# A change to a kernel

A Trainium2 kernel in Tile. Each change is traced through the code before it is run; then its result is given, and at the end why.

## The inputs

The reference program's inputs, by name, type and shape:

~~~text
L0_attn_x: float32 [2, 4096, 256]
L0_attn_time_mix_r: float32 [1, 1, 256]
L0_attn_time_mix_k: float32 [1, 1, 256]
L0_attn_time_mix_v: float32 [1, 1, 256]
L0_attn_W_r: float32 [256, 256]
L0_attn_W_k: float32 [256, 256]
L0_attn_W_v: float32 [256, 256]
L0_attn_W_o: float32 [256, 256]
L0_attn_time_decay: float32 [16, 16]
L0_attn_time_first: float32 [16, 16]
L0_attn_ln_gamma: float32 [256]
L0_attn_ln_beta: float32 [256]
L0_ffn_wqkv: float32 [2, 256, 1536]
L0_ffn_q_scale: float32 [2, 64]
L0_ffn_k_scale: float32 [2, 64]
L0_ffn_wo: float32 [2, 512, 256]
L0_ffn_ln_g: float32 [2, 256]
L0_ffn_ln_b: float32 [2, 256]
L0_ffn_w1: float32 [2, 256, 1364]
L0_ffn_b1: float32 [2, 1364]
L0_ffn_w2: float32 [2, 682, 256]
L0_ffn_b2: float32 [2, 256]
~~~

## The kernel

This version passes the check below.

~~~python
from contextlib import ExitStack
import numpy as np
import concourse.bass as bass
import concourse.tile as tile
from concourse import mybir
from concourse._compat import with_exitstack
F32 = mybir.dt.float32
AF = mybir.ActivationFunctionType
ALU = mybir.AluOpType
AX = mybir.AxisListType
PSUM = bass.MemoryType.PSUM
P = 128
B, S, D = 2, 4096, 256
H_A, HD_A = 16, 16
L, HEADS, DH, W = 2, 8, 64, 128
INNER = HEADS * DH
HID = 682
NM = 6
HC = 114
T = 512
NW = T // P
NB = S // T
LN_EPS = 1e-5
NEG = -1e38
MASKED = -3e38
@with_exitstack
def kernel_body(ctx: ExitStack, tc: tile.TileContext, a: dict, out: bass.AP):
    nc = tc.nc
    const = ctx.enter_context(tc.tile_pool(name="const", bufs=1))
    dram = ctx.enter_context(tc.tile_pool(name="dram", bufs=1, space=bass.MemoryType.DRAM))
    mats = const.tile([P, 4, P], F32, tag="mats", name="mats")
    nc.sync.dma_start(out=mats, in_=a["c_mats"])
    ident, gmat, shmat, edge = (mats[:, i, :] for i in range(4))
    mhalf = const.tile([P, 16], F32, tag="mhalf", name="mhalf")
    nc.gpsimd.memset(mhalf, -0.5)
    x1d = [
        [dram.tile([P, NW, D], F32, tag=f"x1d_{b}_{c}", name=f"x1d_{b}_{c}") for c in range(NB)]
        for b in range(B)
    ]
    def rsqrt_of(dst, var, n, eps, op):
        nc.gpsimd.tensor_scalar(dst, var, eps, None, op)
        nc.gpsimd.tensor_tensor(dst, dst, mhalf[:, :n], ALU.pow)
    def layernorm(pool, src, dst):
        mv = pool.tile([P, NW, 2], F32, tag="ln_mv", name="ln_mv")
        for w in range(NW):
            st = pool.tile([P, 6], F32, tag="ln_st", name="ln_st", bufs=4)
            nc.vector.bn_stats(st, src[:, w, :])
            nc.vector.bn_aggr(mv[:, w, :], st)
        rs = pool.tile([P, NW], F32, tag="ln_rs", name="ln_rs")
        rsqrt_of(rs, mv[:, :, 1], NW, LN_EPS, ALU.add)
        for w in range(NW):
            nc.vector.tensor_scalar(
                dst[:, w, :], src[:, w, :], mv[:, w, 0:1], rs[:, w : w + 1], ALU.subtract, ALU.mult
            )
    with ExitStack() as rctx:
        wp = rctx.enter_context(tc.tile_pool(name="r_w", bufs=1))
        xp = rctx.enter_context(tc.tile_pool(name="r_x", bufs=NB + 2))
        zp = rctx.enter_context(tc.tile_pool(name="r_z", bufs=NB + 1))
        tp = rctx.enter_context(tc.tile_pool(name="r_t", bufs=2))
        sp = rctx.enter_context(tc.tile_pool(name="r_s", bufs=2))
        ps_t = rctx.enter_context(tc.tile_pool(name="r_ps_t", bufs=2, space=PSUM))
        ps_m = rctx.enter_context(tc.tile_pool(name="r_ps_m", bufs=6, space=PSUM))
        vec = wp.tile([P, 7, 2], F32, tag="vec", name="vec")
        nc.sync.dma_start(out=vec, in_=a["p_rwkv"])
        wraw = wp.tile([P, 3, 2, D], F32, tag="wraw", name="wraw")
        nc.sync.dma_start(out=wraw, in_=a["w_rkv"])
        wot = wp.tile([P, 2, D], F32, tag="wot", name="wot")
        nc.sync.dma_start(out=wot, in_=a["w_ot"])
        omt = wp.tile([P, 3, 2], F32, tag="omt", name="omt")
        nc.vector.tensor_scalar(omt, vec[:, 0:3, :], -1.0, 1.0, ALU.mult, ALU.add)
        wnow = wp.tile([P, 3, 2, D], F32, tag="wnow", name="wnow")
        wold = wp.tile([P, 3, 2, D], F32, tag="wold", name="wold")
        for j in range(3):
            for i in range(2):
                nc.vector.tensor_scalar(
                    wnow[:, j, i, :], wraw[:, j, i, :], vec[:, j, i : i + 1], None, ALU.mult
                )
                nc.vector.tensor_scalar(
                    wold[:, j, i, :], wraw[:, j, i, :], omt[:, j, i : i + 1], None, ALU.mult
                )
        wdec = wp.tile([P, 2], F32, tag="wdec", name="wdec")
        nc.scalar.activation(wdec, vec[:, 3, :], AF.Exp)
        nc.vector.tensor_scalar(wdec, wdec, -1.0, None, ALU.mult)
        ufst = vec[:, 4, :]
        gam = vec[:, 5, :]
        bet = vec[:, 6, :]
        def project(b, c, xT_prev):
            x = xp.tile([P, NW, D], F32, tag="x", name="x")
            nc.sync.dma_start(
                out=x, in_=a["x"][b, c * T : (c + 1) * T, :].rearrange("(w p) d -> p w d", p=P)
            )
            xh = tp.tile([P, NW, D], F32, tag="xh", name="xh", bufs=1)
            layernorm(sp, x, xh)
            xT = tp.tile([P, 2, T + 1], F32, tag="xT", name="xT")
            if xT_prev is None:
                nc.gpsimd.memset(xT[:, :, 0:1], 0.0)
            else:
                nc.gpsimd.tensor_copy(xT[:, :, 0:1], xT_prev[:, :, T : T + 1])
            for i in range(2):
                pt = ps_t.tile([P, T], F32, tag="pt", name="pt")
                for w in range(NW):
                    nc.tensor.transpose(
                        pt[:, w * P : (w + 1) * P], xh[:, w, i * P : (i + 1) * P], ident
                    )
                nc.vector.tensor_copy(xT[:, i, 1 : T + 1], pt)
            rkv = []
            for j, tag in ((1, "k"), (2, "v"), (0, "r")):
                dst = tp.tile([P, 2, T], F32, tag=tag, name=tag)
                for o in range(2):
                    pm = ps_m.tile([P, T], F32, tag="pm", name="pm")
                    n = 0
                    for i in range(2):
                        for wt, off in ((wnow, 1), (wold, 0)):
                            nc.tensor.matmul(
                                pm,
                                wt[:, j, i, o * P : (o + 1) * P],
                                xT[:, i, off : off + T],
                                start=(n == 0),
                                stop=(n == 3),
                            )
                            n += 1
                    nc.scalar.copy(dst[:, o, :], pm)
                rkv.append(dst)
            return x, xT, rkv
        def recur(c, rkv, carry, stats):
            k, v, r = rkv
            m_p, s_p, b_p, a_p = carry
            m = tp.tile([P, 2, T + 1], F32, tag="m", name="m")
            s = tp.tile([P, 2, T], F32, tag="s", name="s")
            bb = tp.tile([P, 2, T + 1], F32, tag="bb", name="bb")
            aa = tp.tile([P, 2, T + 1], F32, tag="aa", name="aa")
            for tl, prev, init in ((m, m_p, NEG), (bb, b_p, NEG), (aa, a_p, 0.0)):
                if prev is None:
                    nc.gpsimd.memset(tl[:, :, 0:1], init)
                else:
                    nc.gpsimd.tensor_copy(tl[:, :, 0:1], prev[:, :, T : T + 1])
            g = tp.tile([P, 2, T], F32, tag="t1", name="g")
            e = tp.tile([P, 2, T], F32, tag="t2", name="e")
            for h in range(2):
                nc.vector.tensor_tensor_scan(
                    m[:, h, 1:],
                    wdec[:, h : h + 1].to_broadcast([P, T]),
                    k[:, h, :],
                    m[:, h, 0:1],
                    ALU.add,
                    ALU.max,
                )
                nc.vector.scalar_tensor_tensor(
                    g[:, h, :], m[:, h, :T], wdec[:, h : h + 1], m[:, h, 1:], ALU.add, ALU.subtract
                )
            nc.gpsimd.tensor_tensor(e, k, m[:, :, 1:], ALU.subtract)
            nc.scalar.activation(g, g, AF.Exp)
            nc.scalar.activation(e, e, AF.Exp)
            for h in range(2):
                nc.vector.tensor_tensor_scan(
                    s[:, h, :],
                    g[:, h, :],
                    e[:, h, :],
                    0.0 if s_p is None else s_p[:, h, T - 1 : T],
                    ALU.mult,
                    ALU.add,
                )
            nc.scalar.activation(bb[:, :, 1:], s, AF.Ln)
            nc.vector.tensor_tensor(bb[:, :, 1:], bb[:, :, 1:], m[:, :, 1:], ALU.add)
            cc = tp.tile([P, 2, T], F32, tag="t1", name="cc")
            dd = tp.tile([P, 2, T], F32, tag="t2", name="dd")
            for h in range(2):
                nc.vector.scalar_tensor_tensor(
                    dd[:, h, :], bb[:, h, :T], wdec[:, h : h + 1], k[:, h, :], ALU.add, ALU.subtract
                )
            nc.vector.tensor_scalar(cc, dd, 0.0, None, ALU.min)
            nc.vector.tensor_scalar(dd, dd, 0.0, None, ALU.max)
            nc.scalar.activation(cc, cc, AF.Exp)
            nc.scalar.activation(dd, dd, AF.Exp, scale=-1.0)
            nc.vector.tensor_tensor(dd, dd, v, ALU.mult)
            for h in range(2):
                nc.vector.tensor_tensor_scan(
                    aa[:, h, 1:], cc[:, h, :], dd[:, h, :], aa[:, h, 0:1], ALU.mult, ALU.add
                )
            s1 = tp.tile([P, 2, T], F32, tag="t1", name="s1")
            s2 = tp.tile([P, 2, T], F32, tag="t2", name="s2")
            for h in range(2):
                nc.vector.scalar_tensor_tensor(
                    s2[:, h, :], k[:, h, :], ufst[:, h : h + 1], bb[:, h, :T], ALU.add, ALU.subtract
                )
            nc.scalar.activation(s1, s2, AF.Sigmoid, scale=-1.0)
            nc.scalar.activation(s2, s2, AF.Sigmoid)
            nc.scalar.activation(r, r, AF.Sigmoid)
            nc.gpsimd.tensor_tensor(s2, s2, v, ALU.mult)
            nc.vector.tensor_tensor(s1, s1, aa[:, :, :T], ALU.mult)
            nc.vector.tensor_tensor(s1, s1, s2, ALU.add)
            z = zp.tile([P, 2, T], F32, tag="z", name="z")
            nc.vector.tensor_tensor(z, s1, r, ALU.mult)
            for h in range(2):
                nc.vector.bn_stats(stats[:, h, c, :], z[:, h, :])
            return z, (m, s, bb, aa)
        for b in range(B):
            stats = sp.tile([P, 2, NB, 6], F32, tag="stats", name="stats")
            carry = (None, None, None, None)
            xs, zs = [], []
            x, xT, rkv = project(b, 0, None)
            for c in range(NB):
                xs.append(x)
                this = rkv
                if c + 1 < NB:
                    x, xT, rkv = project(b, c + 1, xT)
                z, carry = recur(c, this, carry, stats)
                zs.append(z)
            mv = sp.tile([P, 2, 2], F32, tag="mv", name="mv")
            for h in range(2):
                nc.vector.bn_aggr(mv[:, h, :], stats[:, h, :, :].rearrange("p c s -> p (c s)"))
            mean, var = mv[:, :, 0], mv[:, :, 1]
            gp = ps_t.tile([P, T], F32, tag="pt", name="gp")
            nc.tensor.matmul(gp[:, 0:2], gmat, mean, start=True, stop=True)
            gm = sp.tile([P, 2], F32, tag="gm", name="gm")
            nc.vector.tensor_copy(gm, gp[:, 0:2])
            dm = sp.tile([P, 2], F32, tag="dm", name="dm")
            nc.vector.tensor_tensor(dm, mean, gm, ALU.subtract)
            nc.vector.tensor_tensor(dm, dm, dm, ALU.mult)
            nc.vector.tensor_tensor(dm, dm, var, ALU.add)
            gv = ps_t.tile([P, T], F32, tag="pt", name="gv")
            nc.tensor.matmul(gv[:, 0:2], gmat, dm, start=True, stop=True)
            sc = sp.tile([P, 2], F32, tag="sc", name="sc")
            nc.vector.tensor_copy(sc, gv[:, 0:2])
            rsqrt_of(sc, sc, 2, LN_EPS, ALU.add)
            nc.vector.tensor_tensor(sc, sc, gam, ALU.mult)
            of = sp.tile([P, 2], F32, tag="of", name="of")
            nc.vector.tensor_tensor(of, gm, sc, ALU.mult)
            nc.vector.tensor_tensor(of, bet, of, ALU.subtract)
            for c in range(NB):
                x, z = xs[c], zs[c]
                for h in range(2):
                    nc.gpsimd.tensor_scalar(
                        z[:, h, :], z[:, h, :], sc[:, h : h + 1], of[:, h : h + 1], ALU.mult, ALU.add
                    )
                for w0 in range(0, NW, 2):
                    py = ps_m.tile([P, 2, D], F32, tag="pm", name="py")
                    for w in range(2):
                        for h in range(2):
                            nc.tensor.matmul(
                                py[:, w, :],
                                z[:, h, (w0 + w) * P : (w0 + w + 1) * P],
                                wot[:, h, :],
                                start=(h == 0),
                                stop=(h == 1),
                            )
                    nc.vector.tensor_tensor(x[:, w0 : w0 + 2, :], x[:, w0 : w0 + 2, :], py, ALU.add)
                nc.sync.dma_start(out=x1d[b][c], in_=x)
    wp = ctx.enter_context(tc.tile_pool(name="f_w", bufs=1))
    xp = ctx.enter_context(tc.tile_pool(name="f_x", bufs=3))
    cp = ctx.enter_context(tc.tile_pool(name="f_c", bufs=1))
    tp = ctx.enter_context(tc.tile_pool(name="f_t", bufs=2))
    sp = ctx.enter_context(tc.tile_pool(name="f_s", bufs=3))
    ps_t = ctx.enter_context(tc.tile_pool(name="f_ps_t", bufs=2, space=PSUM))
    ps_s = ctx.enter_context(tc.tile_pool(name="f_ps_s", bufs=2, space=PSUM))
    ps_m = ctx.enter_context(tc.tile_pool(name="f_ps_m", bufs=4, space=PSUM))
    mask = wp.tile([P, 2 * W], F32, tag="mask", name="mask")
    nc.sync.dma_start(out=mask, in_=a["c_mask"])
    lnp = wp.tile([P, L, 2, 2], F32, tag="lnp", name="lnp")
    nc.sync.dma_start(out=lnp, in_=a["p_ln"])
    b1 = wp.tile([HC, L, 2, NM], F32, tag="b1", name="b1")
    nc.sync.dma_start(out=b1, in_=a["p_b1"])
    b2 = wp.tile([P, L, D], F32, tag="b2", name="b2")
    nc.sync.dma_start(out=b2, in_=a["b2"].partition_broadcast(P))
    qks = wp.tile([P, L, 4 * DH], F32, tag="qks", name="qks")
    nc.sync.dma_start(out=qks, in_=a["p_qk"].partition_broadcast(P))
    wqkv, wo, w1, w2 = [], [], [], []
    for l in range(L):
        for lst, name, shape in (
            (wqkv, "w_qkv", [P, 2, 3 * INNER]),
            (wo, "w_o", [P, INNER // P, D]),
            (w1, "w_1", [P, 2, 2, NM * HC]),
            (w2, "w_2", [HC, NM, D]),
        ):
            t = wp.tile(shape, F32, tag=f"{name}{l}", name=f"{name}{l}")
            nc.sync.dma_start(out=t, in_=a[name][l])
            lst.append(t)
    xTc = [[cp.tile([P, 1], F32, tag=f"xTc{l}{b}", name=f"xTc{l}{b}") for b in range(B)] for l in range(L)]
    xmc = [[cp.tile([P, P], F32, tag=f"xmc{l}{b}", name=f"xmc{l}{b}") for b in range(B)] for l in range(L)]
    for l in range(L):
        for b in range(B):
            nc.gpsimd.memset(xTc[l][b], 0.0)
            nc.gpsimd.memset(xmc[l][b], 0.0)
    kv_prev = [[None] * B for _ in range(L)]
    def attention(l, b, x, tab):
        xT = tp.tile([P, 2, T + 1], F32, tag="xT", name="xT")
        nc.gpsimd.tensor_copy(xT[:, 1, 0:1], xTc[l][b])
        for i in range(2):
            pt = ps_t.tile([P, T], F32, tag="pt", name="pt")
            for w in range(NW):
                nc.tensor.transpose(
                    pt[:, w * P : (w + 1) * P], x[:, w, i * P : (i + 1) * P], ident
                )
            nc.vector.tensor_copy(xT[:, i, 1 : T + 1], pt)
        nc.gpsimd.tensor_copy(xTc[l][b], xT[:, 1, T : T + 1])
        for w in range(NW):
            hT = (xT[:, 0, 1 + w * P : 1 + (w + 1) * P], xT[:, 1, w * P : (w + 1) * P])
            qk = tp.tile([P, 2, HEADS, DH], F32, tag="qk", name="qk")
            tag = f"v{l}{b}" if w == NW - 1 else "v"
            vt = cp.tile([P, INNER], F32, tag=tag, name="vt", bufs=1 if w == NW - 1 else 2)
            tag = f"kT{l}{b}" if w == NW - 1 else "kT"
            kT = cp.tile([P, HEADS // 2, P], F32, tag=tag, name="kT", bufs=1 if w == NW - 1 else 2)
            for j in range(3):
                pm = ps_m.tile([P, INNER], F32, tag="pm", name="pm")
                for i in range(2):
                    nc.tensor.matmul(
                        pm,
                        hT[i],
                        wqkv[l][:, i, j * INNER : (j + 1) * INNER],
                        start=(i == 0),
                        stop=(i == 1),
                    )
                if j < 2:
                    nc.scalar.copy(qk[:, j].rearrange("p h d -> p (h d)"), pm)
                else:
                    nc.scalar.copy(vt, pm)
            t2 = tp.tile([P, 2, HEADS, DH], F32, tag="t2", name="t2")
            nc.scalar.activation(t2, qk, AF.Square)
            rn = sp.tile([P, 2 * HEADS], F32, tag="rn", name="rn")
            nc.vector.tensor_reduce(rn, t2.rearrange("p j h d -> p (j h) d"), AX.X, ALU.add)
            rsqrt_of(rn, rn, 2 * HEADS, 1e-24, ALU.max)
            t1 = tp.tile([P, 2, HEADS, DH], F32, tag="t1", name="t1")
            t2 = tp.tile([P, 2, HEADS, DH], F32, tag="t2", name="t2r")
            hf = DH // 2
            for j in range(2):
                co = tab[:, w, 0, j, :].unsqueeze(1)
                si = tab[:, w, 1, j, :].unsqueeze(1)
                nc.vector.tensor_tensor(
                    t1[:, j], qk[:, j], co.to_broadcast([P, HEADS, DH]), ALU.mult
                )
                nc.gpsimd.tensor_tensor(
                    t2[:, j, :, :hf],
                    qk[:, j, :, hf:],
                    si[:, :, :hf].to_broadcast([P, HEADS, hf]),
                    ALU.mult,
                )
                nc.gpsimd.tensor_tensor(
                    t2[:, j, :, hf:],
                    qk[:, j, :, :hf],
                    si[:, :, hf:].to_broadcast([P, HEADS, hf]),
                    ALU.mult,
                )
            nc.vector.tensor_tensor(t1, t1, t2, ALU.add)
            t1f = t1.rearrange("p j h d -> p (j h) d")
            nc.vector.tensor_tensor(
                t1f, t1f, rn.unsqueeze(2).to_broadcast([P, 2 * HEADS, DH]), ALU.mult
            )
            qT = tp.tile([P, HEADS // 2, P], F32, tag="qT", name="qT")
            for j, dst in ((0, qT), (1, kT)):
                pt = ps_t.tile([P, HEADS // 2, P], F32, tag="pt", name="ptq")
                for hp in range(HEADS // 2):
                    nc.tensor.transpose(
                        pt[:, hp, :],
                        t1[:, j, 2 * hp : 2 * hp + 2, :].rearrange("p h d -> p (h d)"),
                        ident,
                    )
                nc.scalar.copy(dst, pt)
            prev = kv_prev[l][b]
            srcs = [(1, kT, vt)] if prev is None else [(0, *prev), (1, kT, vt)]
            c0 = srcs[0][0]
            nsum = sp.tile([P, HEADS], F32, tag="nsum", name="nsum")
            po = ps_m.tile([P, HEADS, DH], F32, tag="pm", name="po")
            for g in range(4):
                par = g % 2
                heads = [4 * (g // 2) + par, 4 * (g // 2) + par + 2]
                r0 = par * DH
                sim = ps_s.tile([P, 2, 2, W], F32, tag="sim", name="sim")
                for n, h in enumerate(heads):
                    for cidx, kk, _ in srcs:
                        nc.tensor.matmul(
                            sim[:, n, cidx, :],
                            qT[r0 : r0 + DH, h // 2, :],
                            kk[r0 : r0 + DH, h // 2, :],
                            start=True,
                            stop=True,
                        )
                pr = tp.tile([P, 2, 2, W], F32, tag="pr", name="pr", bufs=3)
                nmx = sp.tile([P, 2], F32, tag="nmx", name="nmx", bufs=4)
                for n, h in enumerate(heads):
                    ph = pr[:, n, c0:, :].rearrange("p c j -> p (c j)")
                    nc.vector.tensor_tensor_reduce(
                        ph,
                        sim[:, n, c0:, :].rearrange("p c j -> p (c j)"),
                        mask[:, c0 * W :],
                        -1.0,
                        3.0e38,
                        ALU.add,
                        ALU.min,
                        nmx[:, n : n + 1],
                    )
                    nc.scalar.activation(
                        ph,
                        ph,
                        AF.Exp,
                        bias=nmx[:, n : n + 1],
                        scale=-1.0,
                        accum_out=nsum[:, h : h + 1],
                    )
                ppt = ps_t.tile([P, 2, 2, W], F32, tag="pt", name="ppt")
                for n in range(2):
                    for cidx, _, _ in srcs:
                        nc.tensor.transpose(ppt[:, n, cidx, :], pr[:, n, cidx, :], ident)
                pT = tp.tile([P, 2, 2, W], F32, tag="pT", name="pT")
                if g % 2 == 0:
                    nc.vector.tensor_copy(pT[:, :, c0:, :], ppt[:, :, c0:, :])
                else:
                    nc.scalar.copy(pT[:, :, c0:, :], ppt[:, :, c0:, :])
                for n, h in enumerate(heads):
                    for si_, (cidx, _, vv) in enumerate(srcs):
                        nc.tensor.matmul(
                            po[:, h, :],
                            pT[:, n, cidx, :],
                            vv[:, h * DH : (h + 1) * DH],
                            start=(si_ == 0),
                            stop=(si_ == len(srcs) - 1),
                        )
            kv_prev[l][b] = (kT, vt)
            nc.vector.reciprocal(nsum, nsum)
            o = tp.tile([P, HEADS, DH], F32, tag="o", name="o")
            nc.vector.tensor_tensor(o, po, nsum.unsqueeze(2).to_broadcast([P, HEADS, DH]), ALU.mult)
            pt = ps_t.tile([P, HEADS // 2, P], F32, tag="pt", name="pto")
            for hp in range(HEADS // 2):
                nc.tensor.transpose(
                    pt[:, hp, :], o[:, 2 * hp : 2 * hp + 2, :].rearrange("p h d -> p (h d)"), ident
                )
            oT = tp.tile([P, HEADS // 2, P], F32, tag="oT", name="oT")
            nc.scalar.copy(oT, pt)
            py = ps_m.tile([P, D], F32, tag="pm", name="py")
            for hp in range(HEADS // 2):
                nc.tensor.matmul(
                    py,
                    oT[:, hp, :],
                    wo[l][:, hp, :],
                    start=(hp == 0),
                    stop=(hp == HEADS // 2 - 1),
                )
            nc.vector.tensor_tensor(x[:, w, :], x[:, w, :], py, ALU.add)
    def feed_forward(l, b, x):
        ph = ps_m.tile([P, NW, P], F32, tag="pm", name="psh")
        nc.tensor.matmul(ph, shmat, x[:, :, P:], start=True, stop=False)
        nc.tensor.matmul(ph[:, 1:, :], edge, x[:, : NW - 1, P:], start=False, stop=False)
        nc.tensor.matmul(ph[:, 0, :], edge, xmc[l][b], start=False, stop=True)
        nc.gpsimd.tensor_copy(xmc[l][b], x[:, NW - 1, P:])
        mv = sp.tile([P, NW, 2], F32, tag="mv", name="mv")
        for w in range(NW):
            st = sp.tile([P, 2, 6], F32, tag="st", name="st", bufs=4)
            nc.vector.bn_stats(st[:, 0, :], x[:, w, :P])
            nc.vector.bn_stats(st[:, 1, :], ph[:, w, :])
            nc.vector.bn_aggr(mv[:, w, :], st.rearrange("p s k -> p (s k)"))
        rs = sp.tile([P, NW], F32, tag="rs", name="rs")
        rsqrt_of(rs, mv[:, :, 1], NW, LN_EPS, ALU.add)
        hn = tp.tile([P, NW, D], F32, tag="hn", name="hn", bufs=1)
        for w in range(NW):
            for i, src in ((0, x[:, w, :P]), (1, ph[:, w, :])):
                nc.vector.tensor_scalar(
                    hn[:, w, i * P : (i + 1) * P],
                    src,
                    mv[:, w, 0:1],
                    rs[:, w : w + 1],
                    ALU.subtract,
                    ALU.mult,
                )
        hT = tp.tile([P, 2, T], F32, tag="hT", name="hT", bufs=1)
        for i in range(2):
            pt = ps_t.tile([P, T], F32, tag="pt", name="pth")
            for w in range(NW):
                nc.tensor.transpose(
                    pt[:, w * P : (w + 1) * P], hn[:, w, i * P : (i + 1) * P], ident
                )
            nc.scalar.activation(
                hT[:, i, :], pt, AF.Identity, bias=lnp[:, l, 1, i : i + 1], scale=lnp[:, l, 0, i : i + 1]
            )
        nc.gpsimd.tensor_tensor(
            x, x, b2[:, l, :].unsqueeze(1).to_broadcast([P, NW, D]), ALU.add
        )
        hm = tp.tile([HC, NM, T], F32, tag="hm", name="hm", bufs=1)
        for m in range(NM):
            pag = []
            for s in (1, 0):
                pm = ps_m.tile([HC, T], F32, tag="pm", name="pm1")
                for i in range(2):
                    nc.tensor.matmul(
                        pm,
                        w1[l][:, i, s, m * HC : (m + 1) * HC],
                        hT[:, i, :],
                        start=(i == 0),
                        stop=(i == 1),
                    )
                pag.append(pm)
            gl = tp.tile([HC, T], F32, tag="gl", name="gl")
            nc.scalar.activation(gl, pag[0], AF.Gelu, bias=b1[:, l, 1, m : m + 1])
            nc.vector.scalar_tensor_tensor(
                hm[:, m, :], pag[1], b1[:, l, 0, m : m + 1], gl, ALU.add, ALU.mult
            )
        for w0 in range(0, NW, 2):
            py = ps_m.tile([P, 2, D], F32, tag="pm", name="py2")
            for w in range(2):
                for m in range(NM):
                    nc.tensor.matmul(
                        py[:, w, :],
                        hm[:, m, (w0 + w) * P : (w0 + w + 1) * P],
                        w2[l][:, m, :],
                        start=(m == 0),
                        stop=(m == NM - 1),
                    )
            nc.vector.tensor_tensor(x[:, w0 : w0 + 2, :], x[:, w0 : w0 + 2, :], py, ALU.add)
    for c in range(NB):
        x1, x = [], []
        for b in range(B):
            t = xp.tile([P, NW, D], F32, tag="x1", name="x1")
            nc.sync.dma_start(out=t, in_=x1d[b][c])
            x1.append(t)
            t = xp.tile([P, NW, D], F32, tag="x", name="x", bufs=2)
            layernorm(sp, x1[b], t)
            x.append(t)
        for l in range(L):
            tab = tp.tile([P, NW, 2, 2, DH], F32, tag="tab", name="tab")
            nc.sync.dma_start(out=tab, in_=a["c_rot"][c])
            nc.gpsimd.tensor_tensor(
                tab.rearrange("p w s j d -> p w (s j d)"),
                tab.rearrange("p w s j d -> p w (s j d)"),
                qks[:, l, :].unsqueeze(1).to_broadcast([P, NW, 4 * DH]),
                ALU.mult,
            )
            for b in range(B):
                attention(l, b, x[b], tab)
            for b in range(B):
                feed_forward(l, b, x[b])
        for b in range(B):
            nc.vector.tensor_tensor(x1[b], x1[b], x[b], ALU.add)
            nc.sync.dma_start(
                out=out[b, c * T : (c + 1) * T, :].rearrange("(w p) d -> p w d", p=P), in_=x1[b]
            )
def _constants():
    f = np.float32
    p = np.arange(P)
    mats = np.zeros((P, 4, P), f)
    mats[:, 0, :] = np.eye(P)
    mats[:, 1, :] = (p[:, None] // HD_A == p[None, :] // HD_A) / f(HD_A)
    mats[:, 2, :] = p[:, None] == p[None, :] - 1
    mats[P - 1, 3, 0] = 1.0
    j = np.arange(2 * W)
    mask = np.where((j[None, :] >= p[:, None]) & (j[None, :] <= p[:, None] + W), f(0), f(MASKED))
    half = np.arange(0, DH, 2, dtype=f)
    inv = f(1) / np.power(f(10000.0), half / f(DH))
    t = np.arange(S, dtype=f)
    freqs = t[:, None] * inv[None, :]
    base = (half + f(0.4 * DH)) / f(1.4 * DH)
    power = (t - f(S // 2)) / f(W // 2)
    scale = np.power(base[None, :], power[:, None])
    cos, sin = np.cos(freqs), np.sin(freqs)
    rot = np.empty((S, 2, 2, DH), f)
    for q, sc in ((0, scale * f(8)), (1, f(1) / scale)):
        rot[:, 0, q, :] = np.concatenate([cos * sc, cos * sc], -1)
        rot[:, 1, q, :] = np.concatenate([-sin * sc, sin * sc], -1)
    rot = rot.reshape(NB, NW, P, 2, 2, DH).transpose(0, 2, 1, 3, 4, 5)
    return {"c_mats": mats, "c_mask": mask.astype(f), "c_rot": np.ascontiguousarray(rot)}
def _laid_out(i):
    n = lambda k: np.asarray(i[k])
    ch = lambda v: v.reshape(2, P).T
    d = {"x": n("L0_attn_x")}
    names = ("time_mix_r", "time_mix_k", "time_mix_v", "time_decay", "time_first", "ln_gamma", "ln_beta")
    d["p_rwkv"] = np.stack([ch(n("L0_attn_" + k)) for k in names], 1)
    d["w_rkv"] = np.stack(
        [n("L0_attn_" + k).T.reshape(2, P, D).transpose(1, 0, 2) for k in ("W_r", "W_k", "W_v")], 1
    )
    d["w_ot"] = n("L0_attn_W_o").T.reshape(2, P, D).transpose(1, 0, 2)
    d["w_qkv"] = n("L0_ffn_wqkv").reshape(L, 2, P, 3 * INNER).transpose(0, 2, 1, 3)
    d["w_o"] = n("L0_ffn_wo").reshape(L, INNER // P, P, D).transpose(0, 2, 1, 3)
    pad = NM * HC - HID
    w1 = np.pad(n("L0_ffn_w1").reshape(L, D, 2, HID), ((0, 0), (0, 0), (0, 0), (0, pad)))
    d["w_1"] = w1.reshape(L, 2, P, 2, NM * HC).transpose(0, 2, 1, 3, 4)
    w2 = np.pad(n("L0_ffn_w2"), ((0, 0), (0, pad), (0, 0)))
    d["w_2"] = w2.reshape(L, NM, HC, D).transpose(0, 2, 1, 3)
    b1 = np.pad(n("L0_ffn_b1").reshape(L, 2, HID), ((0, 0), (0, 0), (0, pad)))
    d["p_b1"] = b1.reshape(L, 2, NM, HC).transpose(3, 0, 1, 2)
    d["b2"] = n("L0_ffn_b2")
    d["p_ln"] = np.stack([n("L0_ffn_ln_g"), n("L0_ffn_ln_b")], 1).reshape(L, 2, 2, P).transpose(3, 0, 1, 2)
    qk = np.stack([n("L0_ffn_q_scale"), n("L0_ffn_k_scale")], 1)
    swapped = np.concatenate([qk[..., DH // 2 :], qk[..., : DH // 2]], -1)
    d["p_qk"] = np.stack([qk, swapped], 1).reshape(L, 4 * DH)
    return {k: np.ascontiguousarray(v) for k, v in d.items()}
def kernel(**inputs):
    import concourse.bacc as _bacc
    from concourse.bass_utils import run_bass_kernel_spmd as _run
    nc = _bacc.Bacc("TRN2", target_bir_lowering=False, num_devices=1)
    arrays, args = {}, {}
    for name, v in {**_laid_out(inputs), **_constants()}.items():
        arrays[f"in_{name}_dram"] = v
        args[name] = nc.dram_tensor(
            f"in_{name}_dram", v.shape, mybir.dt.from_np(v.dtype), kind="ExternalInput"
        ).ap()
    out = nc.dram_tensor("out_0_dram", (B, S, D), F32, kind="ExternalOutput").ap()
    with tile.TileContext(nc) as tc:
        kernel_body(tc, args, out)
    r = _run(nc, [arrays], core_ids=[0])
    return r.results[0]["out_0_dram"]
~~~

## The check

Each version is built for the chip and then run in the instruction-level simulator with its race detector on. The run must end, and the outputs must be finite and agree with the reference within bounds. A version can fail by a data race, a semaphore race, a deadlock, NaN or inf, wrong values, a read of memory that it has not written, or a refusal by the build. The simulator fills memory that was never written with NaN and refuses most reads of bytes that still belong to an earlier tile. Tile gives a tile its slot at its first write; tiles of one tag take their slots in the order in which the code first writes them, while other ready work may be reordered; a deadlock over slots is found when the kernel is built.

## Change 1, to the kernel above

~~~diff
--- before.py
+++ after.py
@@ -253,7 +253,8 @@
     sp = ctx.enter_context(tc.tile_pool(name="f_s", bufs=3))
     ps_t = ctx.enter_context(tc.tile_pool(name="f_ps_t", bufs=2, space=PSUM))
     ps_s = ctx.enter_context(tc.tile_pool(name="f_ps_s", bufs=2, space=PSUM))
-    ps_m = ctx.enter_context(tc.tile_pool(name="f_ps_m", bufs=4, space=PSUM))
+    ps_o = ctx.enter_context(tc.tile_pool(name="f_ps_o", bufs=1, space=PSUM))
+    ps_m = ctx.enter_context(tc.tile_pool(name="f_ps_m", bufs=3, space=PSUM))
     mask = wp.tile([P, 2 * W], F32, tag="mask", name="mask")
     nc.sync.dma_start(out=mask, in_=a["c_mask"])
     lnp = wp.tile([P, L, 2, 2], F32, tag="lnp", name="lnp")
@@ -282,7 +283,8 @@
             nc.gpsimd.memset(xTc[l][b], 0.0)
             nc.gpsimd.memset(xmc[l][b], 0.0)
     kv_prev = [[None] * B for _ in range(L)]
-    def attention(l, b, x, tab):
+    hf = DH // 2
+    def transposed(l, b, x):
         xT = tp.tile([P, 2, T + 1], F32, tag="xT", name="xT")
         nc.gpsimd.tensor_copy(xT[:, 1, 0:1], xTc[l][b])
         for i in range(2):
@@ -293,135 +295,158 @@
                 )
             nc.vector.tensor_copy(xT[:, i, 1 : T + 1], pt)
         nc.gpsimd.tensor_copy(xTc[l][b], xT[:, 1, T : T + 1])
-        for w in range(NW):
-            hT = (xT[:, 0, 1 + w * P : 1 + (w + 1) * P], xT[:, 1, w * P : (w + 1) * P])
-            qk = tp.tile([P, 2, HEADS, DH], F32, tag="qk", name="qk")
-            tag = f"v{l}{b}" if w == NW - 1 else "v"
-            vt = cp.tile([P, INNER], F32, tag=tag, name="vt", bufs=1 if w == NW - 1 else 2)
-            tag = f"kT{l}{b}" if w == NW - 1 else "kT"
-            kT = cp.tile([P, HEADS // 2, P], F32, tag=tag, name="kT", bufs=1 if w == NW - 1 else 2)
-            for j in range(3):
-                pm = ps_m.tile([P, INNER], F32, tag="pm", name="pm")
-                for i in range(2):
+        return xT
+    def project(l, b, w, xT, tab):
+        hT = (xT[:, 0, 1 + w * P : 1 + (w + 1) * P], xT[:, 1, w * P : (w + 1) * P])
+        qk = tp.tile([P, 2, HEADS, DH], F32, tag="qk", name="qk")
+        last = w == NW - 1
+        vt = cp.tile(
+            [P, INNER], F32, tag=f"v{l}{b}" if last else "v", name="vt", bufs=1 if last else 5
+        )
+        for j in range(3):
+            pm = ps_m.tile([P, INNER], F32, tag="pm", name="pm")
+            for i in range(2):
+                nc.tensor.matmul(
+                    pm,
+                    hT[i],
+                    wqkv[l][:, i, j * INNER : (j + 1) * INNER],
+                    start=(i == 0),
+                    stop=(i == 1),
+                )
+            if j < 2:
+                nc.scalar.copy(qk[:, j].rearrange("p h d -> p (h d)"), pm)
+            else:
+                nc.scalar.copy(vt, pm)
+        sq = tp.tile([P, 2, HEADS, DH], F32, tag="t2", name="sq")
+        nc.scalar.activation(sq, qk, AF.Square)
+        rn = sp.tile([P, 2 * HEADS], F32, tag="rn", name="rn")
+        nc.vector.tensor_reduce(rn, sq.rearrange("p j h d -> p (j h) d"), AX.X, ALU.add)
+        rsqrt_of(rn, rn, 2 * HEADS, 1e-24, ALU.max)
+        t2 = tp.tile([P, 2, HEADS, DH], F32, tag="t2", name="t2")
+        for j in range(2):
+            co = tab[:, w, 0, j, :].unsqueeze(1)
+            si = tab[:, w, 1, j, :].unsqueeze(1)
+            for to, of in ((slice(0, hf), slice(hf, DH)), (slice(hf, DH), slice(0, hf))):
+                nc.gpsimd.tensor_tensor(
+                    t2[:, j, :, to],
+                    qk[:, j, :, of],
+                    si[:, :, to].to_broadcast([P, HEADS, hf]),
+                    ALU.mult,
+                )
+            nc.vector.tensor_tensor(
+                qk[:, j], qk[:, j], co.to_broadcast([P, HEADS, DH]), ALU.mult
+            )
+        nc.vector.tensor_tensor(qk, qk, t2, ALU.add)
+        qkf = qk.rearrange("p j h d -> p (j h) d")
+        nc.vector.tensor_tensor(
+            qkf, qkf, rn.unsqueeze(2).to_broadcast([P, 2 * HEADS, DH]), ALU.mult
+        )
+        return qk, vt
+    def transposed_qk(l, b, w, qk):
+        qT = tp.tile([P, HEADS // 2, P], F32, tag="qT", name="qT")
+        last = w == NW - 1
+        kT = cp.tile(
+            [P, HEADS // 2, P],
+            F32,
+            tag=f"kT{l}{b}" if last else "kT",
+            name="kT",
+            bufs=1 if last else 5,
+        )
+        for j, dst in ((0, qT), (1, kT)):
+            pt = ps_t.tile([P, HEADS // 2, P], F32, tag="pt", name="ptq")
+            for hp in range(HEADS // 2):
+                nc.tensor.transpose(
+                    pt[:, hp, :],
+                    qk[:, j, 2 * hp : 2 * hp + 2, :].rearrange("p h d -> p (h d)"),
+                    ident,
+                )
+            nc.scalar.copy(dst, pt)
+        return qT, kT
+    class Window:
+        def __init__(self, l, b, w, x, qT, kT, vt):
+            self.l, self.b, self.w, self.x, self.qT = l, b, w, x, qT
+            prev = kv_prev[l][b]
+            self.srcs = [(1, kT, vt)] if prev is None else [(0, *prev), (1, kT, vt)]
+            kv_prev[l][b] = (kT, vt)
+            self.nsum = sp.tile([P, HEADS], F32, tag="nsum", name="nsum")
+            self.po = None
+            self.pr = {}
+        @staticmethod
+        def heads(g):
+            h = 4 * (g // 2) + g % 2
+            return (h, h + 2)
+        def scores(self, g):
+            c0 = self.srcs[0][0]
+            r0 = (g % 2) * DH
+            sim = ps_s.tile([P, 2, 2, W], F32, tag="sim", name="sim")
+            for n, h in enumerate(self.heads(g)):
+                for c, kT, _ in self.srcs:
                     nc.tensor.matmul(
-                        pm,
-                        hT[i],
-                        wqkv[l][:, i, j * INNER : (j + 1) * INNER],
+                        sim[:, n, c, :],
+                        self.qT[r0 : r0 + DH, h // 2, :],
+                        kT[r0 : r0 + DH, h // 2, :],
+                        start=True,
+                        stop=True,
+                    )
+            pr = tp.tile([P, 2, 2, W], F32, tag="pr", name="pr", bufs=3)
+            nmx = sp.tile([P, 2], F32, tag="nmx", name="nmx", bufs=4)
+            for n, h in enumerate(self.heads(g)):
+                ph = pr[:, n, c0:, :].rearrange("p c j -> p (c j)")
+                nc.vector.tensor_tensor_reduce(
+                    ph,
+                    sim[:, n, c0:, :].rearrange("p c j -> p (c j)"),
+                    mask[:, c0 * W :],
+                    -1.0,
+                    3.0e38,
+                    ALU.add,
+                    ALU.min,
+                    nmx[:, n : n + 1],
+                )
+                nc.scalar.activation(
+                    ph,
+                    ph,
+                    AF.Exp,
+                    bias=nmx[:, n : n + 1],
+                    scale=-1.0,
+                    accum_out=self.nsum[:, h : h + 1],
+                )
+            self.pr[g] = pr
+        def values(self, g):
+            c0 = self.srcs[0][0]
+            pr = self.pr.pop(g)
+            if self.po is None:
+                self.po = ps_o.tile([P, HEADS, DH], F32, tag="po", name="po")
+            ppt = ps_t.tile([P, 2, 2, W], F32, tag="pt", name="ppt")
+            for n in range(2):
+                for c, _, _ in self.srcs:
+                    nc.tensor.transpose(ppt[:, n, c, :], pr[:, n, c, :], ident)
+            pT = tp.tile([P, 2, 2, W], F32, tag="pT", name="pT")
+            if g % 2 == 0:
+                nc.vector.tensor_copy(pT[:, :, c0:, :], ppt[:, :, c0:, :])
+            else:
+                nc.scalar.copy(pT[:, :, c0:, :], ppt[:, :, c0:, :])
+            for n, h in enumerate(self.heads(g)):
+                for i, (c, _, vt) in enumerate(self.srcs):
+                    nc.tensor.matmul(
+                        self.po[:, h, :],
+                        pT[:, n, c, :],
+                        vt[:, h * DH : (h + 1) * DH],
                         start=(i == 0),
-                        stop=(i == 1),
+                        stop=(i == len(self.srcs) - 1),
                     )
-                if j < 2:
-                    nc.scalar.copy(qk[:, j].rearrange("p h d -> p (h d)"), pm)
-                else:
-                    nc.scalar.copy(vt, pm)
-            t2 = tp.tile([P, 2, HEADS, DH], F32, tag="t2", name="t2")
-            nc.scalar.activation(t2, qk, AF.Square)
-            rn = sp.tile([P, 2 * HEADS], F32, tag="rn", name="rn")
-            nc.vector.tensor_reduce(rn, t2.rearrange("p j h d -> p (j h) d"), AX.X, ALU.add)
-            rsqrt_of(rn, rn, 2 * HEADS, 1e-24, ALU.max)
-            t1 = tp.tile([P, 2, HEADS, DH], F32, tag="t1", name="t1")
-            t2 = tp.tile([P, 2, HEADS, DH], F32, tag="t2", name="t2r")
-            hf = DH // 2
-            for j in range(2):
-                co = tab[:, w, 0, j, :].unsqueeze(1)
-                si = tab[:, w, 1, j, :].unsqueeze(1)
-                nc.vector.tensor_tensor(
-                    t1[:, j], qk[:, j], co.to_broadcast([P, HEADS, DH]), ALU.mult
-                )
-                nc.gpsimd.tensor_tensor(
-                    t2[:, j, :, :hf],
-                    qk[:, j, :, hf:],
-                    si[:, :, :hf].to_broadcast([P, HEADS, hf]),
-                    ALU.mult,
-                )
-                nc.gpsimd.tensor_tensor(
-                    t2[:, j, :, hf:],
-                    qk[:, j, :, :hf],
-                    si[:, :, hf:].to_broadcast([P, HEADS, hf]),
-                    ALU.mult,
-                )
-            nc.vector.tensor_tensor(t1, t1, t2, ALU.add)
-            t1f = t1.rearrange("p j h d -> p (j h) d")
+        def normalise(self):
+            nc.vector.reciprocal(self.nsum, self.nsum)
+            self.o = tp.tile([P, HEADS, DH], F32, tag="o", name="o")
             nc.vector.tensor_tensor(
-                t1f, t1f, rn.unsqueeze(2).to_broadcast([P, 2 * HEADS, DH]), ALU.mult
-            )
-            qT = tp.tile([P, HEADS // 2, P], F32, tag="qT", name="qT")
-            for j, dst in ((0, qT), (1, kT)):
-                pt = ps_t.tile([P, HEADS // 2, P], F32, tag="pt", name="ptq")
-                for hp in range(HEADS // 2):
-                    nc.tensor.transpose(
-                        pt[:, hp, :],
-                        t1[:, j, 2 * hp : 2 * hp + 2, :].rearrange("p h d -> p (h d)"),
-                        ident,
-                    )
-                nc.scalar.copy(dst, pt)
-            prev = kv_prev[l][b]
-            srcs = [(1, kT, vt)] if prev is None else [(0, *prev), (1, kT, vt)]
-            c0 = srcs[0][0]
-            nsum = sp.tile([P, HEADS], F32, tag="nsum", name="nsum")
-            po = ps_m.tile([P, HEADS, DH], F32, tag="pm", name="po")
-            for g in range(4):
-                par = g % 2
-                heads = [4 * (g // 2) + par, 4 * (g // 2) + par + 2]
-                r0 = par * DH
-                sim = ps_s.tile([P, 2, 2, W], F32, tag="sim", name="sim")
-                for n, h in enumerate(heads):
-                    for cidx, kk, _ in srcs:
-                        nc.tensor.matmul(
-                            sim[:, n, cidx, :],
-                            qT[r0 : r0 + DH, h // 2, :],
-                            kk[r0 : r0 + DH, h // 2, :],
-                            start=True,
-                            stop=True,
-                        )
-                pr = tp.tile([P, 2, 2, W], F32, tag="pr", name="pr", bufs=3)
-                nmx = sp.tile([P, 2], F32, tag="nmx", name="nmx", bufs=4)
-                for n, h in enumerate(heads):
-                    ph = pr[:, n, c0:, :].rearrange("p c j -> p (c j)")
-                    nc.vector.tensor_tensor_reduce(
-                        ph,
-                        sim[:, n, c0:, :].rearrange("p c j -> p (c j)"),
-                        mask[:, c0 * W :],
-                        -1.0,
-                        3.0e38,
-                        ALU.add,
-                        ALU.min,
-                        nmx[:, n : n + 1],
-                    )
-                    nc.scalar.activation(
-                        ph,
-                        ph,
-                        AF.Exp,
-                        bias=nmx[:, n : n + 1],
-                        scale=-1.0,
-                        accum_out=nsum[:, h : h + 1],
-                    )
-                ppt = ps_t.tile([P, 2, 2, W], F32, tag="pt", name="ppt")
-                for n in range(2):
-                    for cidx, _, _ in srcs:
-                        nc.tensor.transpose(ppt[:, n, cidx, :], pr[:, n, cidx, :], ident)
-                pT = tp.tile([P, 2, 2, W], F32, tag="pT", name="pT")
-                if g % 2 == 0:
-                    nc.vector.tensor_copy(pT[:, :, c0:, :], ppt[:, :, c0:, :])
-                else:
-                    nc.scalar.copy(pT[:, :, c0:, :], ppt[:, :, c0:, :])
-                for n, h in enumerate(heads):
-                    for si_, (cidx, _, vv) in enumerate(srcs):
-                        nc.tensor.matmul(
-                            po[:, h, :],
-                            pT[:, n, cidx, :],
-                            vv[:, h * DH : (h + 1) * DH],
-                            start=(si_ == 0),
-                            stop=(si_ == len(srcs) - 1),
-                        )
-            kv_prev[l][b] = (kT, vt)
-            nc.vector.reciprocal(nsum, nsum)
-            o = tp.tile([P, HEADS, DH], F32, tag="o", name="o")
-            nc.vector.tensor_tensor(o, po, nsum.unsqueeze(2).to_broadcast([P, HEADS, DH]), ALU.mult)
+                self.o, self.po, self.nsum.unsqueeze(2).to_broadcast([P, HEADS, DH]), ALU.mult
+            )
+        def output(self):
             pt = ps_t.tile([P, HEADS // 2, P], F32, tag="pt", name="pto")
             for hp in range(HEADS // 2):
                 nc.tensor.transpose(
-                    pt[:, hp, :], o[:, 2 * hp : 2 * hp + 2, :].rearrange("p h d -> p (h d)"), ident
+                    pt[:, hp, :],
+                    self.o[:, 2 * hp : 2 * hp + 2, :].rearrange("p h d -> p (h d)"),
+                    ident,
                 )
             oT = tp.tile([P, HEADS // 2, P], F32, tag="oT", name="oT")
             nc.scalar.copy(oT, pt)
@@ -430,11 +455,40 @@
                 nc.tensor.matmul(
                     py,
                     oT[:, hp, :],
-                    wo[l][:, hp, :],
+                    wo[self.l][:, hp, :],
                     start=(hp == 0),
                     stop=(hp == HEADS // 2 - 1),
                 )
-            nc.vector.tensor_tensor(x[:, w, :], x[:, w, :], py, ALU.add)
+            x = self.x[:, self.w, :]
+            nc.vector.tensor_tensor(x, x, py, ALU.add)
+    def attention(l, x, tab):
+        xT = [transposed(l, b, x[b]) for b in range(B)]
+        units = [(b, w) for w in range(NW) for b in range(B)]
+        def begin(n):
+            b, w = units[n]
+            return project(l, b, w, xT[b], tab)
+        def window(n, qk, vt):
+            b, w = units[n]
+            qT, kT = transposed_qk(l, b, w, qk)
+            return Window(l, b, w, x[b], qT, kT, vt)
+        before, now = None, window(0, *begin(0))
+        for n in range(len(units)):
+            more = n + 1 < len(units)
+            ahead = begin(n + 1) if more else None
+            now.scores(0)
+            if before is not None:
+                before.output()
+            now.scores(1)
+            now.values(0)
+            now.scores(2)
+            now.values(1)
+            now.scores(3)
+            now.values(2)
+            after = window(n + 1, *ahead) if more else None
+            now.values(3)
+            now.normalise()
+            before, now = now, after
+        before.output()
     def feed_forward(l, b, x):
         ph = ps_m.tile([P, NW, P], F32, tag="pm", name="psh")
         nc.tensor.matmul(ph, shmat, x[:, :, P:], start=True, stop=False)
@@ -449,7 +503,7 @@
             nc.vector.bn_aggr(mv[:, w, :], st.rearrange("p s k -> p (s k)"))
         rs = sp.tile([P, NW], F32, tag="rs", name="rs")
         rsqrt_of(rs, mv[:, :, 1], NW, LN_EPS, ALU.add)
-        hn = tp.tile([P, NW, D], F32, tag="hn", name="hn", bufs=1)
+        hn = tp.tile([P, NW, D], F32, tag="t2", name="hn")
         for w in range(NW):
             for i, src in ((0, x[:, w, :P]), (1, ph[:, w, :])):
                 nc.vector.tensor_scalar(
@@ -522,8 +576,7 @@
                 qks[:, l, :].unsqueeze(1).to_broadcast([P, NW, 4 * DH]),
                 ALU.mult,
             )
-            for b in range(B):
-                attention(l, b, x[b], tab)
+            attention(l, x, tab)
             for b in range(B):
                 feed_forward(l, b, x[b])
         for b in range(B):
~~~

### Trace

1. The diff, in order.
 - Pools: new `ps_o` (bufs=1); `ps_m` goes from 4 to 3.
 - `attention(l, b, x, tab)` is split into `transposed`, `project`, `transposed_qk`, a class `Window`, and a new `attention(l, x, tab)` covering both batches. `hf` moves out.
 - Tags `v` and `kT` go from 2 to 5 buffers for windows 0 to 2; `v{l}{b}` and `kT{l}{b}` stay at 1.
 - `t1` disappears; rotation is done in place in `qk`.
 - `po` moves from `pm` to tag `po`. Output projection of a window is delayed into the next unit.
 - `hn` moves from its own tag to `t2`, bufs 2. The caller's batch loop goes.

2. PSUM banks. `ps_t` 2, `ps_s` 2, `ps_o` 1 and `ps_m` 3 make 8 banks. `po` [P, 8, 64] F32 is 2048 bytes per partition, one bank, and `sim` [P,2,2,128] is also 2048. The count matches the 8 banks that the Trainium skill gives in "PSUM — Partial Sum Buffer". The fit is exact.

3. SBUF. Added: `v` 3 x 2048 and `kT` 3 x 2048, 12288 bytes. Removed: `t1` 2 x 4096 and `hn` 1 x 4096, 12288 bytes. `hn` [P,4,256] is 4096 bytes, the same as `t2` [P,2,8,64], so `t2` does not grow. The net change is 0, so the earlier fit carries over.

4. Names. The `with` block opens no Python scope, so the new `def project` rebinds the recurrent `project`. Could the recurrent loop call the new one? Its calls all run before the later `def` executes, so they get the old one. The methods of `Window` reach `nc`, `tp`, `ps_s`, `mask`, `wo` and `ident` as closures of `kernel_body`, after the second set of pools is bound. `for c, kT, _` binds a local `c`. `heads` is a staticmethod called as `self.heads(g)`. Every name resolves.

5. Unit order. `units` is (0,0), (1,0), (0,1), (1,1), up to (0,3), (1,3) as (b,w), so units 0 to 7.
 - Trip n=0: `now` is unit 0, `begin(1)` projects unit 1, `scores(0)`, no output, then scores and values up to `values(2)`, `window(1)`, `values(3)`, `normalise`.
 - Trip n=3: `begin(4)`, `scores(0)` of unit 3, `before.output()` of unit 2, and so on.
 - Trip n=7: `more` is false, `ahead` and `after` are None; afterwards `before` is unit 7 and the last `before.output()` runs.
 Each unit gets one output, all before `feed_forward`.

6. Does a window see the right previous keys? `__init__` reads `prev = kv_prev[l][b]` and then stores its own pair. Unit n+1 has the same `b` as unit n-1, whose constructor ran one trip earlier. Unit 0 of a chunk finds the pair left by unit 6 of the previous chunk; unit 1 finds unit 7's. In chunk 0 `prev` is None and `c0` is 1, so only index 1 of `sim`, `pr`, `ppt` and `pT` is written and read. The pairing is right.

7. Is a held `v` or `kT` overwritten, or do the slots deadlock? Unit n+1 writes `vt` during trip n. Still needed then are units n-2 (read in unit n's `values`), n-1 and n, so four tiles against five slots. For `kT` the count is no larger. The sixth shared tile, unit 5, needs unit 0's slot; unit 0 is last read by unit 2, earlier in the code.
 The single-buffer `v00` is written in `begin(6)`, at trip 5; its old contents were last read by unit 0's `values(3)` in trip 0. `kT00` is written in `window(6)`, later still. Every release precedes the write that needs it.

8. Can `po` with one slot block? Unit n first writes it in `values(0)`; unit n-1's last reader is `normalise` at the end of trip n-1. `normalise` waits on unit n-1's `values(3)` and `nsum`, and on a free slot of `o`. No cycle appears. `o` then holds the value for the delayed `output`, with two slots: unit n's `o` is read in trip n+1 before unit n+1 normalises.

9. Does `ps_m` with 3 slots suffice? `project` uses three `pm` in turn, each copied out by `nc.scalar.copy` at once. `output` takes one `py`, consumed by its add. In `feed_forward`, `psh` is read for the last time while `hn` is formed, before any `pm1`; then two `pm1` are live together, then `py2`. At most two are needed at once.

10. `pt`, `sim`, `pr`. Each `pt` tile is filled and copied out before the next in code order, including `ptq` between `values(2)` and `values(3)`. `scores` consumes its `sim` itself. `pr`: after `scores(1)` two are live; `values(0)` frees one before `scores(2)`. The maximum is two of three. `nmx` is used only within `scores`. `qT` of unit n+1 is written after `scores(3)` of unit n, and has two slots. These counts all hold.

11. In-place rotation. Is raw `qk` needed after it is scaled? For each j, the two `nc.gpsimd` products read both halves of `qk[:, j]`, and only then does `nc.vector.tensor_tensor` overwrite `qk[:, j]`. `Square` reads `qk` earlier. Tile tracks write-after-read between these engines, so the vector write waits. For `to` = first half, `of` is the second half and the table slice is `si[:, :, :hf]`, as before. `sq` is read by the reduce before its slot is needed again. All operands of the GpSimd products are SBUF. The arithmetic is unchanged.

12. `xT` has two slots and now both batches are live through the whole attention call. Exactly two are written, and the next layer's pair comes after all `project` calls of this one. `xT[:, 0, 0:1]` is never written; `hT[0]` starts at column 1, so it is never read. `x` is updated late by `output`, but the transposed copies were taken first, and `feed_forward` comes after the last output. No stale or unwritten read results.

13. Accumulation groups in `po`. `start` clears the bits of the bank × quadrant, per the Trainium skill's PSUM page, so open groups that each use `start` must not interleave in it. For each head the one or two matmuls run back to back, and now `po` has a bank to itself; other groups placed between `values` calls (`scores`, `output`, `project`) write other banks. Closed heads keep their data, because only bits are cleared. `nsum` columns for all eight heads are written by the four `scores` calls before `reciprocal`.

14. `hn` in tag `t2`: the last attention `t2` is consumed by the add in `begin(7)`. `hn` of each batch is read by the transposes before later uses. It fits the two slots.

15. Weighing. No fault was met. The riskiest new access is the rewrite of shared `v` and `kT` slots one unit ahead while two batches interleave; `bufs=1 if last else 5` covers the four live tiles. The forecast is that the version builds, runs and agrees with the reference.

Verdict before the run: it passes the check (chance of passing: 90 in 100).

### Result

The version passed the check.

## Why change 1 passed

A near version was refused by the build:

~~~text
ValueError: Not enough space for pool "f_t" with 86.0625 kb per partition, max_allocated=0 in MemoryType.SB. There was 77.15625 kb per partition left
  Pool allocated at kernel.py:252
  line 649, in kernel: kernel_body(tc, args, out)
~~~

From that version to this one:

~~~diff
--- before.py
+++ after.py
@@ -323,12 +323,8 @@
         nc.vector.tensor_reduce(rn, sq.rearrange("p j h d -> p (j h) d"), AX.X, ALU.add)
         rsqrt_of(rn, rn, 2 * HEADS, 1e-24, ALU.max)
-        t1 = tp.tile([P, 2, HEADS, DH], F32, tag="t1", name="t1")
         t2 = tp.tile([P, 2, HEADS, DH], F32, tag="t2", name="t2")
         for j in range(2):
             co = tab[:, w, 0, j, :].unsqueeze(1)
             si = tab[:, w, 1, j, :].unsqueeze(1)
-            nc.vector.tensor_tensor(
-                t1[:, j], qk[:, j], co.to_broadcast([P, HEADS, DH]), ALU.mult
-            )
             for to, of in ((slice(0, hf), slice(hf, DH)), (slice(hf, DH), slice(0, hf))):
                 nc.gpsimd.tensor_tensor(
@@ -338,11 +334,14 @@
                     ALU.mult,
                 )
-        nc.vector.tensor_tensor(t1, t1, t2, ALU.add)
-        t1f = t1.rearrange("p j h d -> p (j h) d")
+            nc.vector.tensor_tensor(
+                qk[:, j], qk[:, j], co.to_broadcast([P, HEADS, DH]), ALU.mult
+            )
+        nc.vector.tensor_tensor(qk, qk, t2, ALU.add)
+        qkf = qk.rearrange("p j h d -> p (j h) d")
         nc.vector.tensor_tensor(
-            t1f, t1f, rn.unsqueeze(2).to_broadcast([P, 2 * HEADS, DH]), ALU.mult
+            qkf, qkf, rn.unsqueeze(2).to_broadcast([P, 2 * HEADS, DH]), ALU.mult
         )
-        return t1, vt
-    def transposed_qk(l, b, w, t1):
+        return qk, vt
+    def transposed_qk(l, b, w, qk):
         qT = tp.tile([P, HEADS // 2, P], F32, tag="qT", name="qT")
         last = w == NW - 1
@@ -359,5 +358,5 @@
                 nc.tensor.transpose(
                     pt[:, hp, :],
-                    t1[:, j, 2 * hp : 2 * hp + 2, :].rearrange("p h d -> p (h d)"),
+                    qk[:, j, 2 * hp : 2 * hp + 2, :].rearrange("p h d -> p (h d)"),
                     ident,
                 )
@@ -469,7 +468,7 @@
             b, w = units[n]
             return project(l, b, w, xT[b], tab)
-        def window(n, t1, vt):
+        def window(n, qk, vt):
             b, w = units[n]
-            qT, kT = transposed_qk(l, b, w, t1)
+            qT, kT = transposed_qk(l, b, w, qk)
             return Window(l, b, w, x[b], qT, kT, vt)
         before, now = None, window(0, *begin(0))
@@ -505,5 +504,5 @@
         rs = sp.tile([P, NW], F32, tag="rs", name="rs")
         rsqrt_of(rs, mv[:, :, 1], NW, LN_EPS, ALU.add)
-        hn = tp.tile([P, NW, D], F32, tag="hn", name="hn", bufs=1)
+        hn = tp.tile([P, NW, D], F32, tag="t2", name="hn")
         for w in range(NW):
             for i, src in ((0, x[:, w, :P]), (1, ph[:, w, :])):
~~~

The place where the near version failed is SBUF space. The change raises `v` and `kT` from 2 to 5 slots of 2048 bytes, 12288 bytes more in `f_c`, which is opened before `f_t`. The near version did that but kept tag `t1` (2 x 4096) and gave `hn` its own 4096 bytes. The build stopped at `f_t`: 86.0625 kb wanted, 77.15625 left, 8.90625 short.

This version drops `t1` by rotating in `qk`, and writes `hn = tp.tile([P, NW, D], F32, tag="t2", name="hn")`. That returns 8 + 4 = 12 KiB, so `f_t` needs 74.0625 and 3.09375 remain; the small `f_s` tiles, about 1 KiB, fit there. Either saving alone would fail: 78.0625 without `t1`, 82.0625 without `hn` (not run).

The in-place form is sound because, for each `j`, both `nc.gpsimd.tensor_tensor` products read `qk` before the code issues `nc.vector.tensor_tensor(qk[:, j], ...)`, and Tile orders that write after the reads. `t2` already has two 4096-byte slots, the size of `hn`, and the last attention `t2` is consumed earlier. The deciding rule, that a pool must fit in what the earlier pools left, comes from the message.

On a chip. No chip run of this version is shown, and a pass in the simulator leaves that open.

The trace in hindsight. The forecast was right, and step 3 decided it: 12288 bytes added, 12288 removed, net 0. The message confirms the size removed: 86.0625 minus 12 is 74.0625, which the tiles of `f_t` also sum to with `xT` padded to 4128 bytes. Step 11 closed the other half, the in-place `qk`, and step 14 the sharing of `t2`.

Step 6 is too wide: "In chunk 0 `prev` is None" holds only for units 0 and 1; units 2 to 7 find a pair from unit n-2. The finding stands, since `srcs` then has both entries. Step 6 also says that unit n-1's constructor ran one trip earlier; unit n+1 is built in trip n and unit n-1 in trip n-2 (unit 0 before the loop), so it is two trips, and the pairing still holds.

The pass settles the doubts about slots, `po` with one buffer and three `pm`. No step rested on left-out lines.

To carry over. When a change deepens some tags in a nearly full SBUF, add up every tag gained and dropped across the pools. For each buffer saved by working in place or sharing a tag, check that all reads of the old contents come first in the code.
